# A change to a kernel

A Trainium2 kernel in raw Bass. Each change is traced through the code before it is run; then its result is given, and at the end why.

## The inputs

The reference program's inputs, by name, type and shape:

~~~text
L0_attn_x: float32 [16, 256, 128]
L0_attn_gamma_in: float32 [128]
L0_attn_Wq: float32 [128, 1024]
L0_attn_Wk: float32 [128, 1024]
L0_attn_Wv: float32 [128, 1024]
L0_attn_gnn_w: float32 [2, 64, 64]
L0_attn_gnn_b: float32 [2, 64]
L0_attn_lin_w: float32 [64, 64]
L0_attn_lin_b: float32 [64]
L0_attn_Wo: float32 [1024, 128]
L0_attn_gamma_out: float32 [128]
L0_ffn_norm_weight: float32 [128]
L0_ffn_router_weight: float32 [8, 128]
L0_ffn_gate_up_weight: float32 [8, 704, 128]
L0_ffn_down_weight: float32 [8, 128, 352]
L0_ffn_residual_alpha: float32 []
~~~

## The kernel

This version passes the check below. Parts that the changes do not touch are left out, as marked.

~~~python
# ... lines 1 to 3 stand in the diff
P = 128
BATCHES, TOKENS, DIM = 16, 256, 128
HEADS, DHEAD = 16, 64
PAIRS = HEADS // 2
TILES = TOKENS // P
HD = HEADS * DHEAD
ALL = BATCHES * TOKENS
EXPERTS, HID = 8, 352
CHOICES = 2
SIDE = TILES * CHOICES
EARLY = BATCHES - 2
ROOM = BATCHES * TILES
FIRST = EARLY * SIDE - EXPERTS
STEPS = BATCHES * SIDE + EXPERTS - 1
DONE = EARLY * SIDE + EXPERTS - 1
BINS = 2 * EXPERTS
RING = 8
CHUNK = 4
CHUNKS_OUT = BATCHES * TILES // CHUNK
CHUNKS_DONE = EARLY * TILES // CHUNK
ROWS = ALL * CHOICES
# ... lines 25 to 30 stand in the diff
EPS_LN, EPS_RMS = 1e-5, 1e-6
MASKED = -3.0e38
SCALE = DHEAD ** -0.5
f32, f32r, bf16, u32 = mybir.dt.float32, mybir.dt.float32r, mybir.dt.bfloat16, mybir.dt.uint32
ALU = mybir.AluOpType
ACT = mybir.ActivationFunctionType
X = mybir.AxisListType.X
assert SLOT_ROWS % (CLEAR * P) == 0 and RING % 2 == 0
class Signal:
    def __init__(self, sem, per):
        self.sem, self.per = sem, per
    def wait(self, engine, turn, k):
        engine.wait_ge(self.sem, turn * self.per + k)
def build_program(nc, x, wq, wk, wv, wvT, gnn_w, gnn_b, lin_wT, lin_b, wo, gamma_in, gamma_out,
                  norm_w, routerT, guT, downT, alpha, slots, pairs, out):
    ctx = ExitStack()
    attn = ExitStack()
    def sb(name, shape, dt=f32, where=ctx):
        return where.enter_context(nc.sbuf_tensor(name, shape, dt))
    def sem(name):
        return ctx.enter_context(nc.semaphore(name))
    with ctx:
        bank = [ctx.enter_context(nc.psum_tensor(f"bank{i}", [P, 512], f32)) for i in range(8)]
        x_all = sb("x_all", [P, BATCHES * TILES, DIM])
# ... lines 55 to 60 stand in the diff
        warm = sb("warm", [P, 1])
        rtT = sb("rtT", [P, EXPERTS])
        alph = sb("alph", [P, 1])
        lb = sb("lb", [P, 1])
        gin = sb("gin", [P, 1])
        yb = sb("yb", [P, 1])
        yT = sb("yT", [P, TOKENS])
# ... lines 68 to 73 left out
        z4 = sb("z4", [P, SIDE, ROW])
# ... lines 75 to 81 left out
        gap = sb("gap", [P, TILES])
        ratio = sb("ratio", [P, TILES])
        ratio1 = sb("ratio1", [P, TILES])
        ids = sb("ids", [P, BATCHES * TILES, CHOICES], u32)
        eq = sb("eq", [P, CHOICES, TILES, EXPERTS])
        eq_bf = sb("eq_bf", [P, SIDE + 1, EXPERTS], bf16)
        zero = sb("zero", [P, CLEAR * ROW])
# ... lines 89 to 92 left out
        place = sb("place", [P, SIDE, EXPERTS])
        pre_sb = sb("pre_sb", [P, SIDE + 1, EXPERTS])
        row_f = sb("row_f", [P, SIDE])
        row_now = sb("row_now", [P, SIDE], u32)
# ... lines 97 to 111 left out
        bin_tiles = sb("bin_tiles", [P, BINS])
        bin_start = sb("bin_start", [P, BINS + 1])
        bin_end = sb("bin_end", [P, BINS])
        bin_gap = sb("bin_gap", [P, BINS])
        bin_next = sb("bin_next", [P, BINS])
        step_f = sb("step_f", [P, 2, STEPS])
        step_expert = sb("step_expert", [P, STEPS], u32)
# ... lines 119 to 124 stand in the diff
        wvt = at("wvt", [P, PAIRS, P])
        linT = at("linT", [P, P])
        maskf = at("maskf", [P, 2, 2, DHEAD], bf16)
        before_f = at("before_f", [P, P])
        w_hi = at("w_hi", [P, 2, HD], f32r)
        w_lo = at("w_lo", [P, 2, HD], f32r)
        v_hi = at("v_hi", [P, HD], f32r)
# ... lines 132 to 171 left out
        raw_gu = sb("raw_gu", [P, 2, 2 * HID])
        dn = sb("dn", [P, EXPERTS, NC, DIM])
        gu_hi = sb("gu_hi", [P, EXPERTS, 2 * HID], f32r)
        ssg = sb("ssg", [P, 2, HID])
# ... lines 176 to 183 left out
        got = sb("got", [P, BATCHES * TILES, CHOICES, DIM])
        w_x0, w_x, w_small, w_fold = sem("w_x0"), sem("w_x"), sem("w_small"), sem("w_fold")
        w_gin, w_raw = sem("w_gin"), [sem(f"w_raw{i}") for i in range(3)]
        w_gu = [sem(f"w_gu{i}") for i in range(2)]
# ... lines 188 to 199 left out
        s_qk, a_qk = Signal(sem("s_qk"), PAIRS), Signal(sem("a_qk"), PAIRS)
# ... lines 201 to 223 left out
        s_lg, a_ratio = Signal(sem("s_lg"), 1), Signal(sem("a_ratio"), 1)
        d_ch = Signal(sem("d_ch"), 11)
        s_pre = Signal(sem("s_pre"), 1)
        d_pl = Signal(sem("d_pl"), 5)
        z_free = Signal(sem("z_free"), 16 * SIDE)
        w_clear, d_tab, d_pre, d_zt = sem("w_clear"), sem("d_tab"), sem("d_pre"), sem("d_zt")
        w_zin = [sem(f"w_zin{i}") for i in range(RING)]
        w_row = [sem(f"w_row{i}") for i in range(RING)]
        w_got = [sem(f"w_got{i}") for i in range(CHUNKS_OUT)]
        d_sum, p_sum, d_part, p_part = sem("d_sum"), sem("p_sum"), sem("d_part"), sem("p_part")
        s_tz, a_zh, d_zlo = Signal(sem("s_tz"), 1), Signal(sem("a_zh"), 1), Signal(sem("d_zlo"), 1)
# ... lines 235 to 241 stand in the diff
            return bass.ds(b * TILES, TILES)
        SMALL_ALL = 12 * 16
        FOLD_ALL = 6 * 16
        POWERS = (3, 9, 13)
        NORMED = 14
        GAP, ONE_HOT = 3, 7
        TABLE_FIRST, TABLE_REST = 16, 38
        LOGITS, PLACES = slice(0, TILES * EXPERTS), slice(0, (SIDE + 1) * EXPERTS)
        AUX_Z, AUX_LOGITS, AUX_PLACES = slice(P, 3 * P), slice(3 * P, 3 * P + TILES * EXPERTS), \
            slice(3 * P + TILES * EXPERTS, 3 * P + TILES * EXPERTS + (SIDE + 1) * EXPERTS)
# ... lines 252 to 266 left out
        def _(sp):
            xv = x.rearrange("(t p) d -> p t d", p=P)
            sp.dma_start(x_all[:, 0:TILES, :], xv[:, 0:TILES, :]).then_inc(w_x0, 16)
            sp.dma_start(raw[:, 0, :], wq).then_inc(w_raw[0], 16)
            sp.dma_start(raw[:, 1, :], wk).then_inc(w_raw[1], 16)
            sp.dma_start(gin[:, :], gamma_in).then_inc(w_gin, 16)
            sp.dma_start(raw[:, 2, :], wv).then_inc(w_raw[2], 16)
            sp.dma_start(wo_sb[:, :, :], wo.rearrange("(g p) d -> p g d", p=P)).then_inc(w_fold, 16)
            sp.dma_start(wvt[:, :, :], wvT.rearrange("(g p) d -> p g d", p=P)).then_inc(w_fold, 16)
            sp.wait_ge(k_pads, 1)
            for h in range(2):
                at_ = slice(h * DHEAD, (h + 1) * DHEAD)
                sp.dma_start(linT[at_, at_], lin_wT).then_inc(w_fold, 16)
                sp.dma_start(lb[at_, :], lin_b).then_inc(w_fold, 16)
            for h in range(2):
                at_ = slice(h * DHEAD, (h + 1) * DHEAD)
                for l in range(2):
                    sp.dma_start(gw[at_, l, at_], gnn_w[l]).then_inc(w_small, 16)
                    sp.dma_start(gb[at_, l:l + 1], gnn_b[l:l + 1, :].rearrange("o d -> d o")).then_inc(w_small, 16)
            for dst, src in ((normw[:, :], norm_w), (rtT[:, :], routerT),
                             (gout[:, :], gamma_out.to_broadcast([P, DIM])),
                             (alph[:, :], alpha.to_broadcast([P, 1]))):
                sp.dma_start(dst, src).then_inc(w_small, 16)
            sp.dma_start(x_all[:, TILES:, :], xv[:, TILES:, :]).then_inc(w_x, 16)
            sp.wait_ge(k_consts, 1)
            for r in range(0, SLOT_ROWS, CLEAR * P):
                sp.dma_start(slots[r:r + CLEAR * P, :].rearrange("(p r) d -> p (r d)", p=P),
                             zero[:, :]).then_inc(w_clear, 16)
            sp.wait_ge(k_low, 2)
            sp.wait_ge(k_vlow, 2)
            sp.wait_ge(k_casts, 2)
# ... lines 298 to 306 stand in the diff
            def fetch(k):
                t = slice(k * CHUNK, (k + 1) * CHUNK)
                sp.dma_start(got[:, t, :, :], pv[:, t, :, :]).then_inc(w_got[k], 16)
            def store(k):
                if k in BY_POOL:
                    sp.wait_ge(p_sum, BY_POOL.index(k) + 1)
                else:
                    sp.wait_ge(d_sum, sum(i not in BY_POOL for i in range(k)) + 1)
                t = slice(k * CHUNK, (k + 1) * CHUNK)
                sp.dma_start(ov[:, t, :], x_all[:, t, :]).then_inc(w_out, 16)
            def all_rows(j):
                for slot in range(RING):
                    sp.wait_ge(w_row[slot], 16 * used_before(j, slot))
            def load(j, row):
                if j >= RING:
                    sp.wait_ge(w_row[j % RING], 16 * (j // RING))
                sp.dma_start(zin[:, j % RING, :], slots[bass.ds(row, P), :]).then_inc(w_zin[j % RING], 16)
# ... lines 324 to 329 stand in the diff
                    z_free.wait(sp, BATCHES, 0)
                if j % RING == 0:
                    n = min(RING, STEPS - j)
                    sp.load(load_reg[:n], step_row[0:1, j:j + n])
                    rows = [sp.snap(r, min_val=0, max_val=SLOT_ROWS - P) for r in load_reg[:n]]
                load(j, rows[j % RING])
            all_rows(DONE)
            for k in range(CHUNKS_DONE):
                fetch(k)
            for k in range(2):
                store(k)
            all_rows(STEPS)
            for k in range(CHUNKS_DONE, CHUNKS_OUT):
                fetch(k)
            for k in range(2, CHUNKS_OUT):
                store(k)
# ... lines 346 to 351 stand in the diff
            nc.gpsimd.memset(ident[:, :], 0.0)
            nc.gpsimd.memset(maskf[:, :, :, :], 0.0)
            nc.gpsimd.memset(pick[:, :, :], 0.0)
            nc.gpsimd.memset(idw[:, :], 0.0).then_inc(k_shape, 1)
            pool.wait_ge(k_shape, 1)
            nc.gpsimd.affine_select(out=ident[:, :], in_=ident[:, :], compare_op=ALU.not_equal, fill=1.0,
                                    base=0, pattern=[[-1, P]], channel_multiplier=1)
# ... lines 359 to 364 left out
            def low_values():
                pool.wait_ge(k_high, 3)
                for h in range(2):
                    cols = slice(h * 512, (h + 1) * 512)
                    nc.gpsimd.tensor_tensor(v_lo[:, cols], raw[:, 2, cols], v_hi[:, cols].bitcast(f32),
                                            ALU.subtract).then_inc(k_vlow, 1)
            def late_constants():
# ... lines 372 to 388 left out
                nc.gpsimd.iota(zero[:, :].rearrange("p (r d) -> p r d", d=ROW)[:, :, ID].bitcast(u32),
                               pattern=[[1, CLEAR]], base=ROWS, channel_multiplier=CLEAR)
                nc.gpsimd.iota(ids[:, :, :], pattern=[[P * CHOICES, BATCHES * TILES], [1, CHOICES]], base=0,
# ... lines 392 to 397 left out
            def deviation(b, step, d_step):
                d_ln.wait(pool, b, d_step)
                nc.gpsimd.tensor_tensor(rstd[:, :], ve[:, :], half[:, 0:TILES], ALU.pow).then_inc(p_ln.sem, 1)
# ... lines 401 to 415 left out
            def token_power(p, i):
                d_st.wait(pool, p, POWERS[i])
                nc.gpsimd.tensor_tensor(rs4[:, :], ve4[:, :], half[:, :], ALU.pow).then_inc(p_st.sem, 1)
            def scatter(p, c):
                nc.gpsimd.indirect_dma_start(slots, bass.IndirectOffsetOnAxis(ap=row_now[:, c:c + 1], axis=0),
                                             z4[:, c, :], None).then_inc(z_free.sem, 16)
            def rows_out(j):
                d_zout.wait(pool, j, 1)
                nc.gpsimd.indirect_dma_start(
                    pairs, bass.IndirectOffsetOnAxis(ap=zin[:, j % RING, ID:ID + 1].bitcast(u32), axis=0),
                    zout[:, j % RING, :], None, bounds_check=ROWS - 1, oob_is_err=False).then_inc(w_row[j % RING], 16)
            def total(k, n):
                t = slice(k * CHUNK, (k + 1) * CHUNK)
                pool.wait_ge(w_got[k], 16)
                nc.gpsimd.tensor_tensor(got[:, t, 0, :], got[:, t, 0, :], got[:, t, 1, :], ALU.add).then_inc(p_part, 1)
# ... lines 431 to 440 stand in the diff
                graph(b, 1)
                degrees(b, 1)
                graph(b, 2)
                degrees(b, 2)
                graph(b, 3)
                degrees(b, 3)
                graph(b, 4)
# ... lines 448 to 453 left out
                degrees(b, 5)
                if routed is not None:
                    d_pl.wait(pool, routed, 5)
                graph(b, 6)
                if routed is not None:
                    for c in range(SIDE):
                        scatter(routed, c)
# ... lines 461 to 483 stand in the diff
            deviation(0, 1, 7)
            low_values()
            late_constants()
            batch(0, None, None, 1)
            p_deg.wait(pool, 0, PAIRS)
            p_ln.wait(pool, 1, 2)
            pool.wait_ge(k_low, 2)
            pool.wait_ge(k_vlow, 2)
            pool.wait_ge(k_casts, 2)
            pool.wait_ge(k_fold, 3)
# ... lines 494 to 520 stand in the diff
            for n, k in enumerate(BY_POOL):
                total(k, n)
        @block.tensor
        def _(pe):
            def product(o, st, mo, first, last, **more):
                nc_mm = nc.tensor.matmul
                return nc_mm(o, st, mo, start=first, stop=last, **more)
# ... lines 528 to 569 left out
            def queries_keys(b, n, earlier=None):
# ... lines 571 to 579 left out
                product3(bank[0][:, TOKENS:], w_hi[:, 1, cols], w_lo[:, 1, cols],
                         xt_hi[:, :], xt_lo[:, :]).then_inc(s_qk.sem, 1)
            def scores(b, n, before=None, routed=None):
# ... lines 583 to 586 left out
                if n == 1 and routed is not None:
                    d_ch.wait(pe, routed, 1)
# ... lines 589 to 651 left out
            def layer1(b, n):
                if isinstance(b, int) and b == 0 and n == 0:
# ... lines 654 to 681 left out
            def output_graph(b, n):
                a_f2.wait(pe, b, n + 1)
                product(bank[7][:, 0:TOKENS], lwo[:, n, :], f2T[:, n % 4, :], False, False).then_inc(s_og.sem, 1)
            def output_attended(b, n):
                d_a.wait(pe, b, n + 1)
                mm = product(bank[7][:, 0:TOKENS], wo_sb[:, n, :], aT[:, n, :], False, n == PAIRS - 1)
                if n == PAIRS - 1:
                    mm.then_inc(s_y.sem, 1)
            def batch(b, before, routed, after):
# ... lines 691 to 702 left out
                if before is not None:
                    output_attended(before, 5)
                scores(b, 2)
                values_transposed(b, 3)
                if before is not None:
                    output_attended(before, 6)
                    output_graph(before, 4)
# ... lines 710 to 713 left out
                if before is not None:
                    output_graph(before, 5)
# ... lines 716 to 719 left out
                if before is not None:
                    output_graph(before, 6)
                    output_graph(before, 7)
                    output_attended(before, 7)
# ... lines 724 to 749 left out
                output_attended(b, 0)
                layer1(b, 1)
                output_attended(b, 1)
# ... lines 753 to 756 left out
                output_attended(b, 2)
                output_attended(b, 3)
                layer2_in(b, 0)
                output_attended(b, 4)
# ... lines 761 to 773 left out
                output_graph(b, 0)
                output_graph(b, 1)
# ... lines 776 to 784 left out
                output_graph(b, 2)
# ... lines 786 to 799 left out
                output_graph(b, 3)
# ... lines 801 to 809 left out
            def logits(p, o):
                if isinstance(p, int) and p == BATCHES - 1:
# ... lines 812 to 817 left out
            def places(p, o, free=None):
                d_ch.wait(pe, p, ONE_HOT)
# ... lines 820 to 823 left out
                for c in range(SIDE):
                    mm = product(o[:, c + 1:, :], ones_bf[:, :],
                                 eq_bf[:, c:c + 1, :].to_broadcast([P, SIDE - c, EXPERTS]), False, c == SIDE - 1,
# ... lines 827 to 832 left out
            def slots_transposed(j):
                pe.wait_ge(w_zin[j % RING], 16 * (j // RING + 1))
                nc.tensor.transpose(bank[4][:, 0:P], zin[:, j % RING, 0:DIM], ident[:, :]).then_inc(s_tz.sem, 1)
            def sorted_gate_up(j, e):
# ... lines 837 to 839 left out
                def half_of(w, part):
                    return w[:, bass.ds(e, 1), part * HID:(part + 1) * HID].rearrange("p o h -> p (o h)")
                for part in range(2):
                    mm = product3(bank[2 * part + j % 2][:, 0:HID], sz_hi[:, j % 2, :], sz_lo[:, j % 2, :],
                                  half_of(gu_hi, part), half_of(gu_lo, part))
# ... lines 845 to 852 left out
            def routed(k):
                p, last = BATCHES - 2, BATCHES - 1
# ... lines 855 to 864 left out
            def sorted_down(j, e):
                a_ht.wait(pe, j, 1)
                if j >= 1:
                    d_zout.wait(pe, j - 1, 1)
                routed(j)
                for c in range(NC):
# ... lines 871 to 886 stand in the diff
                    if live(j):
                        sorted_gate_up(j, expert[j])
                    if live(j + 1):
                        d_zlo.wait(pe, j + 1, 1)
                        if j + 1 == FIRST:
# ... lines 892 to 899 stand in the diff
                    if live(j + 1):
                        expert[j + 1] = load_expert(j + 1)
                    if live(j - 1):
                        hidden_transposed(j - 1)
            pe.wait_ge(k_ident, 1)
            x_transposed(0, None)
            pe.wait_ge(k_low, 2)
            queries_keys(0, 0)
            values(0, 0, None)
            queries_keys(0, 1)
            pe.wait_ge(k_casts, 1)
            batch(0, None, None, 1)
            batch(1, 0, None, 2)
# ... lines 913 to 925 stand in the diff
        def _(act):
            def copy(o, i, **more):
                return nc.scalar.activation(o, i, ACT.Copy, **more)
            def high_weights():
                for n, o, scale in ((0, w_hi[:, 0, :], 1.0), (1, w_hi[:, 1, :], SCALE), (2, v_hi[:, :], 1.0)):
                    act.wait_ge(w_raw[n], 16)
                    copy(o, raw[:, n, :], scale=scale).then_inc(k_high, 1)
            def folded_lin(part):
                act.wait_ge(k_fold, part + 1)
                copy(lwo[:, 4 * part:4 * part + 4, :],
                     bank[7][:, :].rearrange("p (g n) -> p g n", g=4)).then_inc(k_kept, 1)
            def x_high(b):
                s_xt.wait(act, b, 1)
                copy(xt_hi[:, :], bank[6][:, 0:TOKENS], scale=gin[:, :]).then_inc(a_xt.sem, 1)
            def values(b, c):
                s_v.wait(act, b, c + 1)
                t, h = c % 2, c // 2
                copy(vnat[:, t, h * 512:(h + 1) * 512], bank[VALUE_BANKS[c]][:, :]).then_inc(a_v.sem, 1)
            def queries_keys(b, n):
                s_qk.wait(act, b, n + 1)
                copy(qk[:, n % 2, :], bank[0][:, :]).then_inc(a_qk.sem, 1)
# ... lines 947 to 956 left out
            def values_transposed(b, i):
                s_vt.wait(act, b, i + 1)
                copy(vT[:, 2 * i:2 * i + 2, :],
                     bank[TURNED_BANKS[i]][:, :].rearrange("p (n i) -> p n i", n=2)).then_inc(a_vt.sem, 1)
            def graph(b, n):
                s_t.wait(act, b, n + 1)
                copy(gt0[:, n, :, :], bank[3][:, :].rearrange("p (a i) -> p a i", a=2))
                copy(gt1[:, n, :, :], bank[4][:, 0:2 * P].rearrange("p (a i) -> p a i", a=2)).then_inc(a_gt.sem, 1)
            def mixed_values(b, n):
                d_a.wait(act, b, n + 1)
                copy(gvT[:, n, :], bank[5][:, MIX]).then_inc(a_d.sem, 1)
            def gelu1(b, n):
                if isinstance(b, int) and b == 0 and n == 0:
# ... lines 970 to 975 left out
            def layer2_in(b, n):
                s_g1.wait(act, b, n + 1)
                if n >= 2:
                    s_h2.wait(act, b, n - 1)
                copy(g1[:, n % 2, :, :],
                     bank[L2_IN_BANK][:, 0:TOKENS].rearrange("p (t d) -> p t d", t=TILES)).then_inc(a_g1.sem, 1)
            def gelu2(b, n):
                d_z2.wait(act, b, n + 1)
                if n >= 4:
# ... lines 985 to 990 stand in the diff
                values(b, 1)
                values(b, 2)
                values(b, 3)
                queries_keys(b, 2)
                values_transposed(b, 0)
                exps(b, 1, 0)
# ... lines 997 to 1005 left out
                if routed is not None:
                    shares_ratio(routed)
# ... lines 1008 to 1023 left out
                exps(b, 5, 1)
                graph(b, 3)
                mixed_values(b, 2)
                exps(b, 6, 0)
                exps(b, 6, 1)
                graph(b, 4)
                mixed_values(b, 3)
# ... lines 1031 to 1057 stand in the diff
                mixed_values(b, 7)
# ... lines 1059 to 1064 stand in the diff
                gelu2(b, 5)
                if after is not None:
                    queries_keys(after, 0)
                    values(after, 0)
                gelu2(b, 6)
                gelu2(b, 7)
                if after is not None:
                    queries_keys(after, 1)
            def tokens_transposed(p, o):
                s_zt.wait(act, p, 1)
                copy(zT[:, :], o[:, 0:TOKENS], scale=normw[:, :]).then_inc(a_zt.sem, 1)
            def shares_ratio(p):
                d_ch.wait(act, p, GAP)
                nc.scalar.activation(ratio[:, :], gap[:, :], ACT.Exp, scale=-1.0).then_inc(a_ratio.sem, 1)
            def slots_high(j):
# ... lines 1080 to 1082 left out
                copy(sz_hi[:, j % 2, :], bank[4][:, 0:P], scale=normw[:, :]).then_inc(a_zh.sem, 1)
            def silu(j):
                s_gu.wait(act, 2 * j, 1)
                if j >= 2:
                    d_hid.wait(act, j - 2, 1)
                nc.scalar.activation(ssg[:, j % 2, :], bank[j % 2][:, 0:HID], ACT.Silu).then_inc(a_silu.sem, 1)
            def hidden_transposed(j):
                s_ht.wait(act, j, 1)
                if j >= 2:
                    s_down.wait(act, j - 2, 1)
# ... lines 1093 to 1098 stand in the diff
                    if live(j):
                        silu(j)
                    if live(j + 2):
# ... lines 1102 to 1111 stand in the diff
            act.wait_ge(w_gin, 16)
            x_high(0)
            queries_keys(0, 0)
            values(0, 0)
            queries_keys(0, 1)
            batch(0, None, None, 1)
            batch(1, 0, None, 2)
            with act.Fori(2, BATCHES - 1) as b:
                batch(b, b - 1, b - 2, b + 1)
            batch(BATCHES - 1, BATCHES - 2, BATCHES - 3, None)
            sorted_stage()
        @block.vector
        def _(dve):
            V = nc.vector
            def low_weights(n):
                dve.wait_ge(k_high, n + 1)
                V.scalar_tensor_tensor(w_lo[:, n, :], raw[:, n, :], (1.0, SCALE)[n], w_hi[:, n, :].bitcast(f32),
                                       ALU.mult, ALU.subtract).then_inc(k_low, 1)
# ... lines 1130 to 1143 left out
            def folded_values():
# ... lines 1145 to 1148 left out
                V.tensor_tensor(cy_lo[:, :], bank[7][:, 0:P], cy_hi[:, :].bitcast(f32),
                                ALU.subtract).then_inc(k_cy, 1)
# ... lines 1151 to 1168 left out
            def normalise(b, step, power, o, src):
                p_ln.wait(dve, b, power)
                for t in range(TILES):
                    done = V.tensor_scalar(o[:, t, :], src(t), mv_[:, t, 0:1], rstd[:, t:t + 1],
                                           ALU.subtract, ALU.mult)
                done.then_inc(d_ln.sem, 1)
            def x_tile(b):
                return lambda t: x_all[:, bass.ds(b * TILES + t, 1), :].rearrange("p o d -> p (o d)")
# ... lines 1177 to 1190 left out
            def x_low(b):
                a_xt.wait(dve, b, 1)
                V.scalar_tensor_tensor(xt_lo[:, :], bank[6][:, 0:TOKENS], gin[:, :],
                                       xt_hi[:, :].bitcast(f32), ALU.mult, ALU.subtract).then_inc(d_xt.sem, 1)
# ... lines 1195 to 1219 left out
            def difference(b, n):
                s_deg.wait(dve, b, n + 1)
                V.tensor_tensor(dT[:, :], bank[5][:, MIX], vT[:, n, :], ALU.subtract).then_inc(d_d.sem, 1)
# ... lines 1223 to 1225 left out
            def output_bias(b):
                s_y.wait(dve, b, 1)
                V.tensor_scalar(yT[:, :], bank[7][:, 0:TOKENS], yb[:, :], None, ALU.add).then_inc(d_yT.sem, 1)
# ... lines 1229 to 1233 left out
                s_f1.wait(dve, b, n + 1)
                if n >= 2:
                    a_f1.wait(dve, b, n - 1)
                V.tensor_tensor(z1[:, n % 2, :], bank[L1_BANK][:, 0:TOKENS], vT[:, n, :], ALU.add).then_inc(d_z1.sem, 1)
            def layer2_out(b, n):
                s_h2.wait(dve, b, n + 1)
                if n >= 2:
# ... lines 1241 to 1251 stand in the diff
                if routed is not None:
                    take_logits(routed, bank[6][:, LOGITS])
                if before is None:
                    small_weights()
                    dve.wait_ge(w_x, 16)
                if after is not None:
                    norm_step(after, 0)
# ... lines 1259 to 1279 left out
                if before is not None:
                    output_bias(before)
# ... lines 1282 to 1316 left out
                attended(b, 4)
                layer1_out(b, 2)
                if routed is not None:
                    place_tokens(routed, 0)
                    place_tokens(routed, 1)
                adjacency(b, 7)
                layer1_out(b, 3)
# ... lines 1324 to 1331 stand in the diff
                if before is not None:
                    norm_tokens(before, 2)
                if after is not None:
                    norm_step(after, 2)
                if before is not None:
                    norm_tokens(before, 3)
                layer1_out(b, 4)
# ... lines 1339 to 1346 stand in the diff
                    norm_step(after, 3)
# ... lines 1348 to 1355 stand in the diff
                attended(b, 6)
                layer1_out(b, 5)
                if after is None:
                    table_first(2)
                if before is not None:
                    norm_tokens(before, 6)
                layer1_out(b, 6)
                if after is None:
                    table_first(3)
# ... lines 1365 to 1379 stand in the diff
                    x_low(after)
# ... lines 1381 to 1399 stand in the diff
                def done(self, ins):
                    self.n += 1
                    ins.then_inc(self.steps.sem, 1)
                def ready(self):
                    self.steps.wait(dve, self.turn, self.n)
                def ready_ahead(self):
                    wait_ahead(self.steps, self.turn, self.n)
            def norm_tokens(p, step):
                now = tokens(p)
                x1 = x_all[:, now, :]
                def tile(whole, t):
                    return whole[:, bass.ds(p * TILES + t, 1), :].rearrange("p o d -> p (o d)")
# ... lines 1412 to 1428 left out
                def normalised(src, s, power):
                    p_st.wait(dve, p, power)
                    for t in range(TILES):
                        last = V.tensor_scalar(t4[:, t, :], src(t), mv4[:, t, 0:1], rs4[:, t:t + 1],
                                               ALU.subtract, ALU.mult)
# ... lines 1434 to 1483 left out
            def take_logits(p, o):
                s_lg.wait(dve, p, 1)
                Steps(d_ch, p, 0).done(V.tensor_copy(lg[:, :, :], o.rearrange("p (t e) -> p t e", t=TILES)))
            def choose(p, part):
                if part == 0:
                    s = Steps(d_ch, p, 1)
# ... lines 1490 to 1494 left out
                    s.done(V.tensor_tensor(gap[:, :], top[:, :, 0], top[:, :, 1], ALU.subtract))
# ... lines 1496 to 1498 left out
                elif part == 'index':
                    s = Steps(d_ch, p, 3)
# ... lines 1501 to 1505 left out
                elif part == 'hot':
                    s = Steps(d_ch, p, 5)
# ... lines 1508 to 1513 left out
                    s.done(V.tensor_copy(eq_bf[:, 0:SIDE, :], eq[:, :, :, :].rearrange("p r t e -> p (r t) e")))
                    assert s.n == ONE_HOT
                else:
                    def w(r):
                        return z4[:, r * TILES:(r + 1) * TILES, SHARE]
                    a_ratio.wait(dve, p, 1)
                    s = Steps(d_ch, p, 7)
                    s.done(V.tensor_scalar(ratio1[:, :], ratio[:, :], 1.0, None, ALU.add))
# ... lines 1522 to 1526 left out
                    s.done(V.tensor_tensor(w(1), w(0), ratio[:, :], ALU.mult))
                    assert s.n == d_ch.per
# ... lines 1529 to 1531 left out
            def place_tokens(p, part):
                if part == 0:
                    dve.wait_ge(d_pre, p + 1)
                    s = Steps(d_pl, p, 0)
                    s.done(V.tensor_tensor(place[:, :, :], pre_sb[:, 0:SIDE, :],
                                           next_row[:, :].unsqueeze(1).to_broadcast([P, SIDE, EXPERTS]), ALU.add))
# ... lines 1538 to 1540 left out
                    s.done(V.tensor_tensor(next_row[:, :], next_row[:, :], pre_sb[:, SIDE, :], ALU.add))
# ... lines 1542 to 1548 left out
            class Table:
# ... lines 1550 to 1562 left out
                def counts(self):
                    self.ready()
                    self.then(V.tensor_tensor(used[:, :], next_row[:, :], first_row[:, :], ALU.subtract))
                    self.ready()
            REST = STEPS - FIRST
            def table_first(i):
# ... lines 1569 to 1603 left out
                if i == 4:
# ... lines 1605 to 1607 left out
                    t.then(V.tensor_tensor(used[:, :], last_step[:, :], tiles_full[:, :], ALU.subtract))
                    assert t.n == TABLE_FIRST
            def table_rest(i):
# ... lines 1611 to 1613 left out
                if i == 0:
# ... lines 1615 to 1620 left out
                    t.then(V.tensor_tensor(bin_tiles[:, early], tiles_early[:, :], done[:, :], ALU.subtract))
# ... lines 1622 to 1628 left out
                if i == 2:
                    d_pl.wait(dve, BATCHES, 0)
# ... lines 1631 to 1633 left out
                if i == 3:
                    t = Table(TABLE_FIRST + 9)
                    t.ready()
                    t.then(V.tensor_tensor(bin_tiles[:, late], tiles_all[:, :], tiles_early[:, :], ALU.subtract))
# ... lines 1638 to 1642 left out
                if i == 4:
# ... lines 1644 to 1647 left out
                    t.then(V.tensor_tensor(bin_gap[:, :], bin_start[:, 1:], bin_start[:, 0:BINS], ALU.subtract))
                    t.ready()
                    t.then(V.tensor_tensor(bin_gap[:, :], bin_gap[:, :], bin_tiles[:, :], ALU.subtract))
# ... lines 1651 to 1673 left out
            def slots_low(j):
                a_zh.wait(dve, j, 1)
                V.scalar_tensor_tensor(sz_lo[:, j % 2, :], bank[4][:, 0:P], normw[:, :],
                                       sz_hi[:, j % 2, :].bitcast(f32), ALU.mult, ALU.subtract).then_inc(d_zlo.sem, 1)
            def sorted_hidden(j):
# ... lines 1679 to 1682 left out
                V.tensor_tensor(shid[:, j % 2, 0:HID], bank[2 + j % 2][:, 0:HID], ssg[:, j % 2, :],
                                ALU.mult).then_inc(d_hid.sem, 1)
            def slots_out(j):
# ... lines 1686 to 1688 left out
                V.tensor_scalar(zout[:, j % RING, :], bank[7][:, 0:DIM], zin[:, j % RING, SHARE:SHARE + 1], None,
                                ALU.mult).then_inc(d_zout.sem, 1)
            def last_transposed(o):
                s_zt.wait(dve, BATCHES - 1, 1)
                V.tensor_scalar(zT[:, :], o, normw[:, :], None, ALU.mult).then_inc(d_zt, 1)
            def taken_from_bank(k):
                p, last = BATCHES - 2, BATCHES - 1
# ... lines 1696 to 1705 left out
            def routed(j):
                p, last = BATCHES - 2, BATCHES - 1
# ... lines 1708 to 1719 left out
            def total(k, n):
                t = slice(k * CHUNK, (k + 1) * CHUNK)
                dve.wait_ge(w_got[k], 16)
                V.tensor_tensor(got[:, t, 0, :], got[:, t, 0, :], got[:, t, 1, :], ALU.add).then_inc(d_part, 1)
                dve.wait_ge(d_part, n + 1)
                V.tensor_tensor(x_all[:, t, :], x_all[:, t, :], got[:, t, 0, :], ALU.add).then_inc(d_sum, 1)
# ... lines 1726 to 1739 stand in the diff
                        taken_from_bank(j - 2)
                        slots_out(j - 2)
                    routed(j)
            dve.wait_ge(w_x0, 16)
            for i in range(5):
                norm_step(0, i)
# ... lines 1746 to 1755 left out
            with dve.Fori(2, BATCHES - 1) as b:
                batch(b, b - 1, b - 2, b + 1)
            batch(BATCHES - 1, BATCHES - 2, BATCHES - 3, None)
# ... lines 1759 to 1761 left out
def kernel(**inputs):
    import numpy as np
    import concourse.bacc as bacc
    from concourse.bass_utils import run_bass_kernel_spmd
    a = {n[3:]: np.asarray(v) for n, v in inputs.items()}
    given = dict(
# ... lines 1768 to 1771 left out
        routerT=a["ffn_router_weight"].T, guT=a["ffn_gate_up_weight"].transpose(0, 2, 1),
# ... lines 1773 to 1776 left out
    slots = nc.dram_tensor("slots", (SLOT_ROWS, ROW), f32, kind="Internal").ap()
    pairs = nc.dram_tensor("pairs", (ROWS + CLEAR * P, DIM), f32, kind="Internal").ap()
# ... lines 1779 to 1781 left out
    return r.results[0]["out"].reshape(BATCHES, TOKENS, DIM)
~~~

## The check

Each version is built for the chip and then run in the instruction-level simulator with its race detector on. The run must end, and the outputs must be finite and agree with the reference within bounds. A version can fail by a data race, a semaphore race, a deadlock, NaN or inf, wrong values, a read of memory that it has not written, or a refusal by the build. The simulator fills memory that was never written with NaN and refuses most reads of bytes that still belong to an earlier tile.

## Change 1, to the kernel above

~~~diff
--- before.py
+++ after.py
@@ -1,3 +1,4 @@
+import math
 from contextlib import ExitStack
 import concourse.bass as bass
 from concourse import mybir
@@ -25,6 +26,7 @@
 ROW = DIM + 2
 ID, SHARE = DIM, DIM + 1
 CLEAR = 8
+PART = 2 * HID // (BATCHES - 2)
 SLOT_ROWS = (EXPERTS * ROOM + EXPERTS) * P
 CHUNKS = [(c, min(P, HID - c)) for c in range(0, HID, P)]
 NC = len(CHUNKS)
@@ -55,6 +57,7 @@
         y_now = sb("y_now", [P, TILES, DIM])
         ident = sb("ident", [P, P])
         half = sb("half", [P, TILES])
+        inv_e = sb("inv_e", [P, TILES])
         gout = sb("gout", [P, DIM])
         normw = sb("normw", [P, 1])
         hold = sb("hold", [P, 2])
@@ -119,6 +122,9 @@
         step_row = sb("step_row", [P, STEPS], u32)
         zin = sb("zin", [P, RING, ROW])
         gu_lo = sb("gu_lo", [P, EXPERTS, 2 * HID], f32r)
+        zin_flat = zin[:, :, :].rearrange("p r d -> p (r d)")
+        gu_part = zin_flat[:, 0:EXPERTS * PART].rearrange("p (e h) -> p e h", e=EXPERTS)
+        gu_top = zin_flat[:, EXPERTS * PART:2 * EXPERTS * PART].bitcast(f32r).rearrange("p (e h) -> p e h", e=EXPERTS)
         def at(name, shape, dt=f32):
             return sb(name, shape, dt, attn)
         raw = at("raw", [P, 3, HD])
@@ -235,7 +241,8 @@
         s_gu, a_silu, d_hid = Signal(sem("s_gu"), 1), Signal(sem("a_silu"), 1), Signal(sem("d_hid"), 1)
         s_ht, a_ht = Signal(sem("s_ht"), 1), Signal(sem("a_ht"), 1)
         s_down, d_zout = Signal(sem("s_down"), 1), Signal(sem("d_zout"), 1)
-        k_gu_hi, k_gu_lo, w_out = sem("k_gu_hi"), sem("k_gu_lo"), sem("w_out")
+        k_gu_hi, w_out = sem("k_gu_hi"), sem("w_out")
+        w_part, a_top, p_low = Signal(sem("w_part"), 16), Signal(sem("a_top"), 1), Signal(sem("p_low"), 1)
         def xt(t):
             return slice(t * P, (t + 1) * P)
         def tokens(b):
@@ -298,9 +305,17 @@
             sp.wait_ge(k_fold, 3)
             for c, (at_, n) in enumerate(CHUNKS):
                 sp.dma_start(dn[0:n, :, c, :], downT[:, at_:at_ + n, :].rearrange("e p d -> p e d")).then_inc(w_dn, 16)
-            for e in range(EXPERTS):
-                if e >= 2:
-                    sp.wait_ge(k_gu_lo, e - 1)
+            for e in range(2):
+                sp.dma_start(raw_gu[:, e, :], guT[e]).then_inc(w_gu[e], 16)
+            def part_load(b):
+                sp.dma_start(gu_part, guT[:, :, bass.ds((b - 1) * PART, PART)].rearrange("e p h -> p e h")).then_inc(
+                    w_part.sem, 16)
+            part_load(1)
+            with sp.Fori(2, BATCHES - 1) as b:
+                p_low.wait(sp, b - 1, 0)
+                part_load(b)
+            for e in range(2, EXPERTS):
+                sp.wait_ge(k_gu_hi, e - 1)
                 sp.dma_start(raw_gu[:, e % 2, :], guT[e]).then_inc(w_gu[e % 2], 16)
             ov = out.rearrange("(t p) d -> p t d", p=P)
             pv = pairs[0:ROWS, :].rearrange("(t p c) d -> p t c d", p=P, c=CHOICES)
@@ -324,6 +339,7 @@
             load_reg = [sp.alloc_register(f"load_row{i}") for i in range(RING)]
             for j in range(STEPS):
                 if j == 0:
+                    p_low.wait(sp, BATCHES - 2, 0)
                     sp.wait_ge(d_tab, TABLE_FIRST)
                 if j == FIRST:
                     sp.wait_ge(d_tab, TABLE_REST)
@@ -346,6 +362,7 @@
             sp.wait_ge(w_out, 16 * CHUNKS_OUT)
         @block.gpsimd
         def _(pool):
+            nc.gpsimd.memset(inv_e[:, :], math.exp(-1.0))
             nc.gpsimd.memset(half[:, :], -0.5).then_inc(k_half, 1)
             nc.gpsimd.memset(gw[:, :, :], 0.0)
             nc.gpsimd.memset(linT[:, :], 0.0).then_inc(k_pads, 1)
@@ -431,10 +448,15 @@
                 pool.wait_ge(p_part, n + 1)
                 nc.gpsimd.tensor_tensor(x_all[:, t, :], x_all[:, t, :], got[:, t, 0, :], ALU.add).then_inc(p_sum, 1)
                 pool.wait_ge(p_sum, n + 1)
-            def gate_up_low(e):
-                pool.wait_ge(k_gu_hi, e + 1)
-                nc.gpsimd.tensor_tensor(gu_lo[:, e, :], raw_gu[:, e % 2, :], gu_hi[:, e, :].bitcast(f32),
-                                        ALU.subtract).then_inc(k_gu_lo, 1)
+            def gate_up_low(b):
+                if isinstance(b, int):
+                    pool.wait_ge(w_clear, 16 * (SLOT_ROWS // (CLEAR * P)))
+                a_top.wait(pool, b, 0)
+                nc.gpsimd.tensor_tensor(gu_lo[:, :, bass.ds((b - 1) * PART, PART)], gu_part, gu_top.bitcast(f32),
+                                        ALU.subtract).then_inc(p_low.sem, 1)
+            def shares_ratio(p):
+                d_ch.wait(pool, p, GAP)
+                nc.gpsimd.tensor_tensor(ratio[:, :], inv_e[:, :], gap[:, :], ALU.pow).then_inc(a_ratio.sem, 1)
             def batch(b, before, routed, after):
                 graph(b, 0)
                 degrees(b, 0)
@@ -461,23 +483,16 @@
                 degrees(b, 6)
                 graph(b, 7)
                 degrees(b, 7)
+                if before is not None and after is not None:
+                    gate_up_low(b)
                 if after is not None:
                     deviation(after, 1, 7)
-                if after is None:
-                    for e in range(0, 3):
-                        gate_up_low(e)
                 if before is not None:
                     token_power(before, 1)
                 if routed is not None:
                     z_free.wait(pool, routed, z_free.per)
-                if after is None:
-                    for e in range(3, 5):
-                        gate_up_low(e)
                 if before is not None:
                     token_power(before, 2)
-                if after is None:
-                    for e in range(5, EXPERTS):
-                        gate_up_low(e)
             pool.wait_ge(k_half, 1)
             deviation(0, 0, 3)
             more_constants()
@@ -494,27 +509,28 @@
             nc.gpsimd.memset(dn[CHUNKS[-1][1]:P, :, NC - 1, :], 0.0).then_inc(k_dn0, 1)
             pool.wait_ge(k_dn0, 1)
             batch(1, 0, None, 2)
-            pool.wait_ge(w_clear, 16 * (SLOT_ROWS // (CLEAR * P)))
             with pool.Fori(2, BATCHES - 1) as b:
                 batch(b, b - 1, b - 2, b + 1)
             batch(BATCHES - 1, BATCHES - 2, BATCHES - 3, None)
             p, last = BATCHES - 2, BATCHES - 1
             for j in range(STEPS + 2):
-                if j == 8:
+                if j == 3:
+                    shares_ratio(p)
+                if j == 24:
+                    shares_ratio(last)
+                if j in (8, 10, 12, 14):
                     d_pl.wait(pool, p, 5)
-                    for c in range(SIDE):
-                        scatter(p, c)
+                    scatter(p, (j - 8) // 2)
                 if j == 9:
                     token_power(last, 0)
-                if j == 14:
+                if j == 15:
                     token_power(last, 1)
                 if j == 18:
                     z_free.wait(pool, last, 0)
                     token_power(last, 2)
-                if j == 29:
+                if j in (29, 31, 33, 35):
                     d_pl.wait(pool, last, 5)
-                    for c in range(SIDE):
-                        scatter(last, c)
+                    scatter(last, (j - 29) // 2)
                 if live(j - 2):
                     rows_out(j - 2)
             d_st.wait(pool, last, 11)
@@ -871,16 +887,26 @@
                     mm = product(bank[7][:, 0:DIM], shT[:, j % 2, c, :],
                                  dn[:, bass.ds(e, 1), c, :].rearrange("p o d -> p (o d)"), c == 0, c == NC - 1)
                 mm.then_inc(s_down.sem, 1)
+            def output_rest():
+                output_attended(BATCHES - 1, 5)
+                output_attended(BATCHES - 1, 6)
+                output_graph(BATCHES - 1, 4)
+                output_graph(BATCHES - 1, 5)
+                output_graph(BATCHES - 1, 6)
+                output_graph(BATCHES - 1, 7)
+                output_attended(BATCHES - 1, PAIRS - 1)
             def sorted_stage():
                 last = BATCHES - 1
                 expert = {0: load_expert(0)}
                 slots_transposed(0)
+                output_rest()
                 d_zlo.wait(pe, 0, 1)
                 slots_transposed(1)
                 d_z1.wait(pe, last, PAIRS)
                 a_g1.wait(pe, last, PAIRS)
                 d_z2.wait(pe, last, PAIRS)
-                pe.wait_ge(k_gu_lo, EXPERTS)
+                p_low.wait(pe, BATCHES - 2, 0)
+                pe.wait_ge(k_gu_hi, EXPERTS)
                 pe.wait_ge(w_dn, 16 * NC)
                 pe.wait_ge(k_dn0, 1)
                 for j in range(STEPS + 2):
@@ -892,8 +918,9 @@
                             pe.wait_ge(d_tab, TABLE_REST)
                     if live(j + 2):
                         slots_transposed(j + 2)
-                    if j == 0:
+                    if j == 1:
                         output_natural(last)
+                    if j == 2:
                         d_y.wait(pe, last, 1)
                     if live(j - 2):
                         sorted_down(j - 2, expert[j - 2])
@@ -913,13 +940,6 @@
             with pe.Fori(2, BATCHES - 1) as b:
                 batch(b, b - 1, b - 2, b + 1)
             batch(BATCHES - 1, BATCHES - 2, BATCHES - 3, None)
-            output_attended(BATCHES - 1, 5)
-            output_attended(BATCHES - 1, 6)
-            output_graph(BATCHES - 1, 4)
-            output_graph(BATCHES - 1, 5)
-            output_graph(BATCHES - 1, 6)
-            output_graph(BATCHES - 1, 7)
-            output_attended(BATCHES - 1, PAIRS - 1)
             pe.wait_ge(d_tab, TABLE_FIRST)
             sorted_stage()
         @block.scalar
@@ -985,6 +1005,14 @@
                     s_og.wait(act, b, n - 3)
                 nc.scalar.activation(f2T[:, n % 4, :], z2[:, n % 2, :], ACT.Gelu,
                                      bias=gb[:, 1:2]).then_inc(a_f2.sem, 1)
+            def gate_up_top(b):
+                w_part.wait(act, b, 0)
+                copy(gu_top, gu_part).then_inc(a_top.sem, 1)
+            def gate_up_high(e):
+                act.wait_ge(w_gu[e % 2], 16 * (e // 2 + 1))
+                if e == 0:
+                    s_qk.wait(act, BATCHES - 1, PAIRS)
+                copy(gu_hi[:, e, :], raw_gu[:, e % 2, :]).then_inc(k_gu_hi, 1)
             def batch(b, before, routed, after):
                 exps(b, 0, 0)
                 exps(b, 0, 1)
@@ -1031,27 +1059,43 @@
                 exps(b, 7, 0)
                 exps(b, 7, 1)
                 gelu1(b, 0)
+                if after is None:
+                    gate_up_high(0)
+                if before is not None and after is not None:
+                    gate_up_top(b)
                 graph(b, 5)
                 gelu1(b, 1)
+                if after is None:
+                    gate_up_high(1)
                 mixed_values(b, 4)
                 gelu1(b, 2)
+                if after is None:
+                    gate_up_high(2)
                 layer2_in(b, 0)
                 layer2_in(b, 1)
                 graph(b, 6)
                 mixed_values(b, 5)
                 layer2_in(b, 2)
                 gelu1(b, 3)
+                if after is None:
+                    gate_up_high(3)
                 gelu2(b, 0)
                 gelu1(b, 4)
+                if after is None:
+                    gate_up_high(4)
                 gelu2(b, 1)
                 layer2_in(b, 3)
                 mixed_values(b, 6)
                 gelu1(b, 5)
+                if after is None:
+                    gate_up_high(5)
                 layer2_in(b, 4)
                 graph(b, 7)
                 gelu2(b, 2)
                 gelu2(b, 3)
                 gelu1(b, 6)
+                if after is None:
+                    gate_up_high(6)
                 layer2_in(b, 5)
                 if after is not None:
                     x_high(after)
@@ -1059,6 +1103,8 @@
                 gelu2(b, 4)
                 layer2_in(b, 6)
                 gelu1(b, 7)
+                if after is None:
+                    gate_up_high(7)
                 layer2_in(b, 7)
                 if before is not None:
                     tokens_transposed(before, bank[6])
@@ -1093,6 +1139,7 @@
                 copy(shT[:, j % 2, :, :],
                      bank[5 + j % 2][:, 0:NC * P].rearrange("p (c n) -> p c n", c=NC)).then_inc(a_ht.sem, 1)
             def sorted_stage():
+                nc.scalar.activation(warm[:, :], half[:, 0:1], ACT.Silu)
                 slots_high(0)
                 slots_high(1)
                 for j in range(STEPS + 1):
@@ -1102,10 +1149,6 @@
                         slots_high(j + 2)
                     if live(j - 1):
                         hidden_transposed(j - 1)
-                    if j == 3:
-                        shares_ratio(BATCHES - 2)
-                    if j == 24:
-                        shares_ratio(BATCHES - 1)
             act.wait_ge(k_half, 1)
             copy(warm[:, :], half[:, 0:1])
             high_weights()
@@ -1241,11 +1284,6 @@
                     a_f2.wait(dve, b, n - 1)
                 V.tensor_tensor(z2[:, n % 2, :], bank[L2_BANK][:, 0:TOKENS], f1T[:, n % 4, :],
                                 ALU.add).then_inc(d_z2.sem, 1)
-            def gate_up_high(e):
-                dve.wait_ge(w_gu[e % 2], 16 * (e // 2 + 1))
-                if e == 0:
-                    s_qk.wait(dve, BATCHES - 1, PAIRS)
-                V.tensor_copy(gu_hi[:, e, :], raw_gu[:, e % 2, :]).then_inc(k_gu_hi, 1)
             def batch(b, before, routed, after):
                 maxima(b, 0, 0)
                 maxima(b, 0, 1)
@@ -1324,8 +1362,6 @@
                 if after is None:
                     table_first(0)
                 layer2_out(b, 0)
-                if after is None:
-                    gate_up_high(0)
                 weights(b, 7)
                 difference(b, 5)
                 attended(b, 5)
@@ -1339,8 +1375,6 @@
                 if after is None:
                     table_first(1)
                 layer2_out(b, 1)
-                if after is None:
-                    gate_up_high(1)
                 if before is not None:
                     norm_tokens(before, 4)
                 if after is not None:
@@ -1348,8 +1382,6 @@
                 if before is not None:
                     norm_tokens(before, 5)
                 layer2_out(b, 2)
-                if after is None:
-                    gate_up_high(2)
                 difference(b, 6)
                 if after is not None:
                     norm_step(after, 4)
@@ -1365,15 +1397,11 @@
                 if after is not None:
                     norm_step(after, 5)
                 layer2_out(b, 3)
-                if after is None:
-                    gate_up_high(3)
                 if before is not None:
                     norm_tokens(before, 7)
                     norm_tokens(before, 8)
                     norm_tokens(before, 9)
                 layer2_out(b, 4)
-                if after is None:
-                    gate_up_high(4)
                 difference(b, 7)
                 attended(b, 7)
                 if after is not None:
@@ -1381,19 +1409,13 @@
                 if before is not None:
                     norm_tokens(before, 10)
                 layer2_out(b, 5)
-                if after is None:
-                    gate_up_high(5)
                 layer1_out(b, 7)
                 if after is None:
                     table_first(4)
                 if before is not None:
                     norm_tokens(before, 11)
                 layer2_out(b, 6)
-                if after is None:
-                    gate_up_high(6)
                 layer2_out(b, 7)
-                if after is None:
-                    gate_up_high(7)
             class Steps:
                 def __init__(self, steps, turn, n):
                     self.steps, self.turn, self.n = steps, turn, n
@@ -1726,14 +1748,14 @@
             def sorted_stage():
                 V.memset(shid[:, :, HID:], 0.0)
                 slots_low(0)
+                output_bias(BATCHES - 1)
                 slots_low(1)
-                output_bias(BATCHES - 1)
                 for j in range(STEPS + 2):
                     if live(j):
                         sorted_hidden(j)
                     if live(j + 2):
                         slots_low(j + 2)
-                    if j == 0:
+                    if j == 1:
                         output_kept(BATCHES - 1)
                     if live(j - 2):
                         s_down.wait(dve, j - 2, 1)
~~~

### Trace

1. Hunks in order:
- `import math` is added, with `PART = 2 * HID // (BATCHES - 2)`.
- `inv_e` is a new tile of 8 bytes per partition.
- `gu_part` and `gu_top` are views over `zin`.
- `k_gu_lo` goes. `w_part` (per 16), `a_top` and `p_low` (per 1) come.
- SP loads `raw_gu` slots 0 and 1, then the parts in a Fori, then experts 2 to 7 behind `k_gu_hi`.
- SP waits for `p_low` before the first `zin` load.
- Pool sets `inv_e`. `gate_up_low(b)` now works on column parts, and a Pool `shares_ratio` appears.
- Pool's last-batch calls go, the `w_clear` wait moves, and the scatters spread over j = 8, 10, 12, 14 and 29, 31, 33, 35.
- PE moves the rest of bank 7 behind `slots_transposed(0)`. `output_natural` moves to j = 1 and the `d_y` wait to j = 2.
- ACT gains `gate_up_top`, `gate_up_high` and a Silu warm-up, and loses two `shares_ratio` calls.
- DVE loses `gate_up_high`. `output_bias` moves before `slots_low(1)`, and `output_kept` moves to j = 1.

2. Sizes of the views. PART = 704 // 14 = 50, since 14 * 50 = 700 and 704 - 700 = 4. `EXPERTS * PART` is 400, so `gu_part` is elements 0 to 399 of `zin` and `gu_top` is 400 to 799. `zin` holds 8 * 130 = 1040 elements. The views are disjoint and in bounds. The floor division leaves a remainder of 4, which step 4 takes up.

3. Does the part handshake hold?
- First trip: `part_load(1)` brings `w_part` to 16. ACT waits 16 * 1, copies, and `a_top` becomes 1. Pool waits 1, subtracts, and `p_low` becomes 1.
- b = 2: SP waits `p_low` >= 1 before overwriting `gu_part`. ACT waits 32, which is posted only after that SP wait, so `gu_top` is not rewritten under Pool's read.
- Middle, b = 8: SP waits 7, ACT waits 128, Pool waits 8.
- Last, b = 14: SP waits 13, ACT waits 224, Pool waits 14.

Only one DMA at a time is outstanding on `w_part`, so the full 16 stands for one load, as the Trainium skill's page "DMA: Bandwidth & Descriptors" requires. The handshake closes on `p_low.wait(sp, b - 1, 0)`.

4. Which columns of `gu_lo` are written? The only printed writer is `gu_lo[:, :, bass.ds((b - 1) * PART, PART)]`, called under `before is not None and after is not None`.
- Batch 0 has `before` None, so there is no call.
- `batch(1, 0, None, 2)` writes columns 0 to 49.
- `Fori(2, 15)` runs b = 2 to 14. At b = 2 it writes 50 to 99, at b = 8 350 to 399, and at b = 14 650 to 699.
- Batch 15 has `after` None, so there is no call.

Columns 700, 701, 702 and 703 of every expert are written by no part. The removed `gate_up_low(e)` wrote `gu_lo[:, e, :]`, all 704.

5. Are those four columns read? `half_of(w, part)` takes `part * HID:(part + 1) * HID`. For part 1 this is 352:704. `sorted_gate_up` calls `product3(..., half_of(gu_hi, part), half_of(gu_lo, part))` into 352 output columns. The second half therefore reads `gu_lo[:, e, 700:704]` at the first sorted step, j = 0. `gu_lo` has an allocation of its own in `ctx`, taken before the `attn` tiles and never aliased in the printed lines. The passing code needed no fill, because its writer covered everything. Some lines are left out and could write there, but none of them has a printed reason to. SP's final loads go to `raw_gu` and feed only `gu_hi`, so they do not repair the tail.

6. What does the value do? The bytes hold the simulator's NaN fill. The up projection's columns 348 to 351 become NaN in bank 2 + j % 2, pass through `shid`, and the third chunk of `sorted_down` spreads them over all of DIM. The origin is the read of unwritten SBUF.

7. Is `gu_hi` complete and safe? ACT runs `gate_up_high(0)` to `(7)` in batch 15, each over all 704 columns. For e = 2 SP waits `k_gu_hi` >= 1, ACT has then finished with slot 0, and `w_gu[0]` rises to 32, which matches `16 * (e // 2 + 1)`. For e = 7 SP waits 6, and `w_gu[1]` reaches 64. From the printed sizes, `raw_gu` takes 5632 bytes and `dn` 12288, so `gu_hi` starts 17920 bytes into the reused area, where `w_hi` began, and ends 40448 bytes in. It covers `w_hi`, `w_lo`, `v_hi` and 2048 bytes of tiles not shown. `s_qk.wait(act, BATCHES - 1, PAIRS)` puts it after PE's last query/key product. No fault is seen.

8. When do the real `zin` loads start? SP waits `p_low.wait(sp, BATCHES - 2, 0)`, that is 14, before j = 0, which is after the last read of both views. PE's wait for the same 14 covers the written columns of `gu_lo`, and `k_gu_hi` >= 8 covers `gu_hi`.

9. The moved `w_clear` wait. `isinstance(b, int)` is true for `batch(1, ...)`, so Pool takes it there once, before any scatter in the Fori, whose `routed` starts at 0. It closes.

10. The ratio on Pool. exp(-1) to the power `gap` equals exp(-gap), with SBUF operands of equal shape [P, 2]. The ACT batches still call their own `shares_ratio` for batches 0 to 13, and Pool does 14 and 15. `d_ch.wait(pool, p, GAP)` places Pool's write after the previous batch's DVE use, so `a_ratio` counts continue to 16 in order.

11. The spread scatters. c = (j - 8) // 2 gives 0, 1, 2, 3, and so does (j - 29) // 2. The first four are issued by j = 14, before `z_free.wait(pool, last, 0)` (960 = 15 * 64) at j = 18. The last four precede step 48 (FIRST), which SP holds for `z_free` of all 16. The placing of DVE's `routed` steps is left out.

12. The PE/DVE order at the stage start. PE issues `slots_transposed(0)`, then `output_rest`, then waits for `d_zlo`. DVE runs `slots_low(0)`, `output_bias`, `slots_low(1)`. `output_bias` needs `s_y` from `output_rest`, which waits only on earlier ACT/DVE work, so no cycle forms. The `d_y` wait at j = 2 precedes `sorted_down(0)`, which reuses bank 7. The banks of `output_natural` and layer 2 are left out.

13. Weighing. The certain fault is the four-column tail of `gu_lo`, read at the first gate/up product on any schedule. It should surface as a read of never-written memory, with NaN in the output as its consequence. No earlier race or cycle was found in the printed lines. The forecast is failure by the uninitialised read.

Verdict before the run: it reads memory that it has not written, or goes out of bounds (chance of passing: 4 in 100).

### Result

The version read memory that it had not written, or went out of bounds.

~~~text
RuntimeError: Attempt to read data for sbuf tensor gu_lo (id: 74) accessed memory that's partially uninitialized
~~~

## Trying a fix

Step 4 found it: `gu_lo` in the message is partially uninitialised because 14 parts of `PART` = 50 leave columns 700 to 703 unwritten. A repair must cover 704 columns in 14 equal-width trips; stride 50 with width 54 ends exactly at 13 * 50 + 54 = 704.

~~~diff
--- before.py
+++ after.py
@@ -27,5 +27,6 @@
 ID, SHARE = DIM, DIM + 1
 CLEAR = 8
-PART = 2 * HID // (BATCHES - 2)
+STRIDE = 2 * HID // (BATCHES - 2)
+PART = 2 * HID - (BATCHES - 3) * STRIDE
 SLOT_ROWS = (EXPERTS * ROOM + EXPERTS) * P
 CHUNKS = [(c, min(P, HID - c)) for c in range(0, HID, P)]
@@ -309,5 +310,5 @@
                 sp.dma_start(raw_gu[:, e, :], guT[e]).then_inc(w_gu[e], 16)
             def part_load(b):
-                sp.dma_start(gu_part, guT[:, :, bass.ds((b - 1) * PART, PART)].rearrange("e p h -> p e h")).then_inc(
+                sp.dma_start(gu_part, guT[:, :, bass.ds((b - 1) * STRIDE, PART)].rearrange("e p h -> p e h")).then_inc(
                     w_part.sem, 16)
             part_load(1)
@@ -453,5 +454,5 @@
                     pool.wait_ge(w_clear, 16 * (SLOT_ROWS // (CLEAR * P)))
                 a_top.wait(pool, b, 0)
-                nc.gpsimd.tensor_tensor(gu_lo[:, :, bass.ds((b - 1) * PART, PART)], gu_part, gu_top.bitcast(f32),
+                nc.gpsimd.tensor_tensor(gu_lo[:, :, bass.ds((b - 1) * STRIDE, PART)], gu_part, gu_top.bitcast(f32),
                                         ALU.subtract).then_inc(p_low.sem, 1)
             def shares_ratio(p):
~~~

Every column of `gu_lo` is now written. The views take 2 * 8 * 54 = 864 of the 1040 elements of `zin`. Neighbouring parts overlap by four columns, rewritten with the same values, and the chain `p_low`, `w_part`, `a_top` orders those writes; the counts stay 14. The main risk is a fault that the first one hid in the sorted stage, such as the bank of the moved `output_natural`, whose body is left out. Passing is more likely than not. Chance of passing: 72 in 100.

The patched version passed the check.

The run confirms the stride of 50 and the width of 54 in the simulator; the patched version was not run on a chip. The patch cures the fault and adds no wait. It gives up a little: 13 parts load and compute four columns that the next part repeats. "must cover 704 columns in 14 equal-width trips" is too strong: `part_load(1)` and `batch(1, 0, None, 2)` stand outside the Fori, so a wider first part could serve. The forecast's hidden fault did not appear.

## Why change 1 failed

The deciding rule comes from the check: every byte that a matmul `product` reads must have been written. Before the change the old `gate_up_low(e)` protected these lines, because it wrote `gu_lo[:, e, :]` whole and no width had to be computed. The message names the tensor, not the reader; the first gate/up product of the sorted stage is the likely one. A chip would be harmed too (not run): leftover SBUF bytes would enter the up projection as weights.

The trace in hindsight. The forecast was right. Step 4 decided it and holds, and step 5 found the likely reader. The semaphore values 16, 128, 224 and 960, the sizes 5632, 12288, 17920 and 40448, and FIRST = 48 recount to the same numbers.

The result settles the doubt in step 5 whether an unseen line fills the tail: none had done so by the read that stopped the run. The NaN spread of step 6 was not seen, since the run ended at that read. The `gu_hi` placement in step 7 rests on left-out allocation lines, and steps 11 and 12 leave DVE's `routed` and the banks of `output_natural` open. The patched version keeps all of these and passed, which clears them in the simulator only.

To carry over. When a whole-tensor write is cut into equal parts sized by floor division, multiply the part width by the number of calls that really run and compare with the end of the highest column range any reader takes.
